# A change to a kernel

A Trainium2 kernel in raw Bass. Each change is traced through the code before it is run; then its result is given, and at the end why.

## The inputs

From the reference program:

~~~python
kernel_name = 'mk_cond_resid_d1_seqx_r4_ac04f9'
~~~

The reference program's inputs, by name, type and shape:

~~~text
x: float32 [32, 64, 1024]
cond_512: float32 [32, 128]
L0_cond_weights: float32 [4, 64, 64, 3]
L0_cond_biases: float32 [4, 64]
L0_cond_mod_w: float32 [4, 64, 128]
L0_cond_mod_b: float32 [4, 64]
~~~

## The kernel

This version passes the check below. Parts that the changes do not touch are left out, as marked.

~~~python
from contextlib import ExitStack
import concourse.bass as bass
from concourse import mybir
F32 = mybir.dt.float32
ACT = mybir.ActivationFunctionType
ALU = mybir.AluOpType
AX_X = mybir.AxisListType.X
P = 128
# ... lines 9 to 15 stand in the diff
    LAYERS, _, _, K = weights.shape
    STYLE = cond.shape[1]
    QUADS = B // 4
    SCALE2 = 1.0 / (C * K * K)
# ... lines 20 to 22 left out
    NR, NF, NH, NT = 5, 9, 7, 9
    EDGE = 4
# ... lines 25 to 27 left out
    ND, NI, NQ = 518, 258, 256
    LATE = 2
    NX, NO_T, NW = 4, 4, 2
    ctx = ExitStack()
    with ctx:
        def sb(name, shape, dt=F32):
            return ctx.enter_context(nc.sbuf_tensor(name, shape, dt))
        def ps(name, shape):
            return ctx.enter_context(nc.psum_tensor(name, shape, F32))
        def sem(name):
            return ctx.enter_context(nc.semaphore(name))
        def bufs(make, name, n, *a):
            return [make(f"{name}{s}", *a) for s in range(n)]
        ident = sb("ident", [P, P])
        ident2 = sb("ident2", [P, C])
        wn = sb("wn", [C, LAYERS, C, K])
# ... lines 44 to 55 left out
        wsumT = sb("wsumT", [C, LAYERS, C])
# ... lines 57 to 62 left out
        pvec = sb("pvec", [P, NPV, B // 2])
        cid2 = sb("cid2", [P, 12, C])
        cid1 = sb("cid1", [C, 8, C])
        coef = sb("coef", [C, len(BLUR), 1])
        prod = sb("prod", [C, K, len(BLUR), C])
# ... lines 68 to 73 stand in the diff
        sqrt_warm = sb("sqrt_warm", [P, 1])
        pe_warm = sb("pe_warm", [P, 256])
        y_st = sb("y_st", [P, 6, C])
        z_st = sb("z_st", [P, 3, P])
        o_st = sb("o_st", [P, 3, C])
        xe = sb("xe", [C, 2, B, WXE])
        xse = sb("xse", [C, 2, B, WXE])
        x0e = sb("x0e", [P, 2, B, WX0 + 1])
        ye = sb("ye", [P, 2, B, WY + 1])
        ze = sb("ze", [P, 2, B, WZ + 1])
        yc = sb("yc", [P, B])
        zc = sb("zc", [P, B])
        oe = sb("oe", [C, B, 2, EDGE])
# ... lines 87 to 89 left out
        dd_sb = sb("dd_sb", [P, 2, 2, 2, NI])
        dx_sb = bufs(sb, "dx_sb", 2, [P, 2, 2, NI])
        x3 = sb("x3", [P, 2, NI])
# ... lines 93 to 98 stand in the diff
        s_sb = sb("s_sb", [P, 2, NQ, 2])
        s_out = sb("s_out", [P, 2, NQ, 2])
        e_out = sb("e_out", [P, 2, NQ, 2])
        ot = bufs(sb, "ot", NO_T, [P, 2, L])
        p_c = bufs(ps, "p_c", 2, [P, 2, 512])
        p_k = ps("p_k", [P, 2, 512])
        p_h = ps("p_h", [P, 2, 512])
        p_x, p_y = p_c
        padded = sem("padded")
        warm_made = sem("warm_made")
        zeroed = sem("zeroed")
# ... lines 110 to 113 left out
        mw_loaded = sem("mw_loaded")
        cond_loaded = sem("cond_loaded")
        b_loaded = sem("b_loaded")
# ... lines 117 to 127 stand in the diff
        act_step = sem("act_step")
        sqrt_done = sem("sqrt_done")
        A_made = sem("A_made")
        R_done = sem("R_done")
# ... lines 132 to 137 stand in the diff
        T_ident = sem("T_ident")
        T_sums = sem("T_sums")
        d_made = sem("d_made")
        dd_made = sem("dd_made")
# ... lines 142 to 146 left out
        bc1_done = sem("bc1_done")
        bc3_done = sem("bc3_done")
        t_made = sem("t_made")
        s_made = sem("s_made")
        seeded = sem("seeded")
        e1_made = sem("e1_made")
        e3_made = sem("e3_made")
        y02_made = sem("y02_made")
        s_scaled = sem("s_scaled")
        e_scaled = sem("e_scaled")
# ... lines 157 to 159 left out
        y13_made = sem("y13_made")
        edge_put = sem("edge_put")
        edge_added = sem("edge_added")
        stored = bufs(sem, "stored", NO_T)
        def wait(eng, s, value):
            if value > 0:
                eng.wait_ge(s, value)
        def view(a, offset, dims):
            return bass.AP(a.tensor, a.offset + offset, [list(a.ap[0])] + [list(n) for n in dims])
        def col(v, n):
            return vec[:, v, n:n + 1]
        def pcol(v, n):
# ... lines 172 to 178 stand in the diff
                              pvec[:, W_ID, 2 * q:2 * q + 2].unsqueeze(2).to_broadcast([P, 2, C]), ALU.mult)\
                .then_inc(di_made, 1)
            eng.wait_ge(T_evac, 4 * (q + 1))
            eng.wait_ge(di_made, q + 1)
            w = Tw[q % NW][:, 4]
            eng.tensor_tensor(w, w, di_sb[:], ALU.add).then_inc(T_ident, 1)
        def sum_blocks(eng, q):
            w = Tw[q % NW]
            eng.wait_ge(T_ident, q + 1)
            eng.tensor_tensor(w[:, B_S:B_S + 4], w[:, 8:0:-2], w[:, 7:0:-2], ALU.add).then_inc(T_sums, 1)
            blk = 2 * C
            eng.wait_ge(T_sums, 3 * q + 1)
            eng.tensor_tensor(w[:, B_SS:B_SS + 2], w[:, B_S:B_S + 4:2], w[:, B_S + 1:B_S + 4:2], ALU.add).then_inc(T_sums, 1)
            a = w[:]
            eng.tensor_tensor(w[:, B_U:B_U + 4].rearrange("p (a b) j c -> p a b (j c)", b=2),
                              view(a, 8 * blk, ((-4 * blk, 2), (-blk, 2), (1, blk))),
                              view(a, 6 * blk, ((-4 * blk, 2), (-blk, 2), (1, blk))), ALU.add).then_inc(T_sums, 1)
        def make_dx(eng, q):
            eng.wait_ge(padded, NX)
            eng.wait_ge(x_loaded[q % NX], 32 * (q // NX + 1))
            wait(eng, bc2_done, q - 1)
            a = xin[q % NX][:]
            eng.tensor_tensor(dx_sb[q % 2][:], view(a, 1, ((XW, 2), (4, 2), (4, NI))),
                              view(a, 3, ((XW, 2), (0, 2), (4, NI))), ALU.subtract).then_inc(dx_made, 1)
        def bank_y02(h):
            return p_k if h else p_b
        def store_last(eng, h, j):
# ... lines 206 to 208 left out
            wait(eng, last_y02_i1, h)
            eng.wait_ge(edge_put, q + 1)
            n = L // 2
            eng.dma_start(out[4 * q + 2 * j:4 * q + 2 * j + 2, :, h * n:(h + 1) * n].rearrange("i c l -> c i l"),
                          ot[q % NO_T][j * C:(j + 1) * C, :, h * n:(h + 1) * n]).then_inc(stored[q % NO_T], 16)
        block = ctx.enter_context(nc.Block())
        @block.gpsimd
        def _(pool):
            pool.memset(ident[:], 0.0).then_inc(zeroed, 1)
            pool.wait_ge(zeroed, 1)
            pool.affine_select(out=ident[:], in_=ident[:], compare_op=ALU.not_equal, fill=1.0, base=0,
# ... lines 220 to 230 stand in the diff
            for dst, k in ((z_st[C:P, 0, 0:C], 0), (z_st[0:C, 1, 0:C], 1), (z_st[0:C, 1, C:P], 0),
                           (z_st[C:P, 1, 0:C], 2), (z_st[C:P, 1, C:P], 1), (z_st[0:C, 2, C:P], 2)):
                pool.tensor_copy(dst, w2T[:, k]).then_inc(made["z_st"], 1)
            pool.wait_ge(made["z_st"], 6)
            pool.wait_ge(made["yc"], 1)
            make_dx(pool, 0)
# ... lines 237 to 242 left out
            for k in range(K):
                pool.tensor_tensor(prod[:, k], wn[:, 1, :, k].unsqueeze(1).to_broadcast([C, n, C]),
                                   coef[:].to_broadcast([C, n, C]), ALU.mult).then_inc(blur_step, 1)
            pool.wait_ge(T_sums, 3)
            for k in range(K):
                pool.wait_ge(blur_step, K + k)
                pool.tensor_tensor(y_st[0:C, k:k + n], y_st[0:C, k:k + n], prod[:, k], ALU.add).then_inc(blur_step, 1)
            pool.wait_ge(blur_step, 2 * K)
            pool.tensor_copy(y_st[C:P, 4:6], y_st[0:C, 2:4]).then_inc(made["y_st"], 1)
# ... lines 252 to 266 left out
                pool.tensor_copy(x0e[C:P, :, :, 0:WX0], x0e[0:C, :, :, 1:WX0 + 1]).then_inc(made["x0e"], 1)
                pool.wait_ge(made["x0e"], 1)
            def finish_y():
                pool.wait_ge(made["e_read"], 4)
                add_offset(ye[:], V_SB1, WY)
                for rows, side, n in ((slice(0, C), 0, 1), (slice(C, P), 1, WY - 1)):
                    pool.tensor_tensor(ye[rows, side, :, n], ye[rows, side, :, n], vec[rows, V_SQ1, 0:B], ALU.add)\
                        .then_inc(made["ye"], 1)
                    pool.wait_ge(made["ye"], 2 if side else 1)
# ... lines 276 to 280 left out
            def finish_out():
                pool.wait_ge(made["e_read"], 8)
                for side in range(2):
                    d = oe[:, :, side, :]
                    first = 4 if side else 1
                    edge_step(pool.tensor_tensor(d, d, xe[:, side, :, first:first + EDGE], ALU.add))
                for h in range(2):
                    of = oe[:].rearrange("c (q j i) s e -> c q j (i s e)", j=2, i=2)[:, :, h]
                    pool.tensor_copy(oep[h * C:(h + 1) * C].rearrange("c (q i) s e -> c q (i s e)", i=2), of)\
                        .then_inc(made["oep"], 1)
            def put_edges(q):
                pool.wait_ge(made["oep"], 2)
                wait(pool, stored[q % NO_T], 32 * (q // NO_T))
                ends = view(ot[q % NO_T][:], 0, ((L, 2), (L - EDGE, 2), (1, EDGE)))
# ... lines 295 to 304 stand in the diff
                    add_ident(pool, q + 1)
# ... lines 306 to 311 stand in the diff
                        put_edges(r)
                if q >= LATE:
                    put_edges(q)
        @block.sync
        def _(sp):
            sp.dma_start(mwn[:], mod_w.rearrange("(t l) c s -> (l c) t s", t=2)).then_inc(mw_loaded, 16)
            sp.dma_start(wn[:], weights.rearrange("l o i k -> o l i k")).then_inc(w_loaded, 16)
            def load(q, j):
                wait(sp, x3_made, q - NX + 1)
                wait(sp, d_made, q - NX + 1)
                wait(sp, dx_made, q - NX + 1)
# ... lines 323 to 325 left out
            def store(q, j):
                sp.wait_ge(y02_made, 2 * q + 2)
                sp.wait_ge(y13_made, 2 * q + 2)
# ... lines 329 to 355 left out
        def _(pe):
# ... lines 357 to 368 left out
            def blurred_halves(l, bank, cid, n):
                for k in range(K):
                    for h in range(2):
                        b0 = 2 + h - k
                        ins = pe.matmul(bank[h * C:(h + 1) * C, 0:n * C], wn[:, l, :, k],
                                        cid[:, b0:b0 + 2 * n - 1:2, :], start=(k == 0), stop=(k == K - 1),
                                        skip_group_check=True)
                return ins
            def keep_busy(times):
                for _ in range(times):
                    pe.matmul(p_h[:, 1, 0:256], pe_warm[:, 0:P], pe_warm[:], start=True, stop=True)
# ... lines 380 to 402 left out
            def sums_turned(half):
# ... lines 404 to 406 left out
                ins.then_inc(put["wsumT"], 1)
            sums_turned(1)
            sums_turned(0)
            blurred_taps(p_h[:, 0], p_y[:, 0], 2).then_inc(put["FT"], 1)
            for half in (1, 0):
                pe.wait_ge(copied["wsumT"], 2 - half)
# ... lines 413 to 416 left out
                ins.then_inc(put["demod"], 1)
            pe.wait_ge(made["bias"], 1)
            keep_busy(1)
            for a in range(K):
                for h in range(2):
                    ins = pe.matmul(p_y[h * C:(h + 1) * C, 1, a * C:(a + 1) * C], wn[:, 3, :, K - 1 - a], ident[0:C, 0:C],
                                    start=True, stop=True)
            ins.then_inc(put["GT"], 1)
# ... lines 425 to 435 stand in the diff
                            rows = slice(j * C, (j + 1) * C)
                            ins = pe.matmul(bank[i * C:(i + 1) * C, j, b * C:(b + K) * C], V_st[rows, K - 1 - b, :],
# ... lines 438 to 447 stand in the diff
                    to = (f + par) // 2
                    for i in range(2):
                        rows = slice(i * C, (i + 1) * C)
                        for j in range(2):
                            ins = pe.matmul(p_k[j * C:(j + 1) * C, i, to * C:(to + n) * C], F_st[rows, f, :],
                                            R_sb[q % 2][rows, j, par::2], start=(f == 0), stop=(f == NF - 1),
# ... lines 454 to 460 stand in the diff
                    pe.wait_ge(R_evac, 4)
                if 2 <= q <= 3:
                    pe.wait_ge(made["e_read"], 2 * (q + 1))
                for k, first, n in ((2, 0, NH), (1, 1, NH), (0, 2, NH - 1)):
                    for i in range(2):
                        for j in range(2):
# ... lines 467 to 472 stand in the diff
                        ins = pe.matmul(p_k[i * C:(i + 1) * C, j, NH * C:(NH + 1) * C], W0_st[rows, 0, :],
                                        H_sb[rows, i, NH - 1], start=True, stop=True, skip_group_check=True)
                ins.then_inc(T_done, 1)
            def part(q, bank, blocks, moving, first=True):
                for n, blk in enumerate(blocks):
                    for i in range(2):
                        rows = slice(i * C, (i + 1) * C)
                        for j in range(2):
                            ins = pe.matmul(bank[j * C:(j + 1) * C, i], Tw[q % NW][rows, blk, j, :],
                                            moving(rows, j, n), start=(first and n == 0), stop=(n == len(blocks) - 1),
                                            skip_group_check=True)
                return ins
            def parity(bank, h):
                return bank[:, :, h::2]
            def half(bank, h):
                return bank[:, :, h * NQ:(h + 1) * NQ]
            def product_a2(q):
                pe.wait_ge(T_sums, 3 * q + 2)
                wait(pe, y02_made, 2 * q)
                pe.wait_ge(x3_made, q + 1)
                part(q, bank_a2(q)[:, :, 0:NQ], (B_SS, B_SS + 1, 0), lambda rows, j, n: x3[rows, j, n:n + NQ])\
                    .then_inc(a2_done, 1)
            def product_bc2(q):
# ... lines 496 to 498 left out
                elif q + 1 < QUADS:
                    pe.wait_ge(seeded, 2 * q)
# ... lines 501 to 504 left out
            def product_a13(q):
                pe.wait_ge(d_made, q + 1)
                wait(pe, seeded, 2 * q)
                pe.wait_ge(T_sums, 3 * (q + 1))
                def odd(of):
                    return lambda rows, j, n: d_sb[q % 2][rows, j, of, 1 + 2 * n:1 + 2 * n + 2 * NQ - 1:2]
                part(q, half(p_a, 0), (B_U, B_U + 2, 0), odd(0), first=(q == 0))
                part(q, half(p_a, 1), (B_U + 1, B_U + 3), odd(1), first=False).then_inc(a13_done, 1)
            def product_bc1(q, half=slice(0, NQ)):
                pe.wait_ge(dd_made, q + 1)
                pe.wait_ge(e1_made, q + 1 + (half.start > 0))
                def moving(s):
                    return lambda rows, j, n: dd_sb[rows, j, 0, s, n + half.start:n + half.stop]
                bank = bank_y02(half.start > 0)[:, :, 0:2 * (half.stop - half.start)]
# ... lines 519 to 531 stand in the diff
                pe.wait_ge(made["xse"], 2)
                pe.wait_ge(copied["w0T"], 1)
                for k in range(K):
                    for side in range(2):
                        ins = pe.matmul(p_y[side * C:(side + 1) * C, 0, 0:B * WX0], w0T[:, k, :],
                                        xse[:, side, :, k:k + WX0], start=(k == 0), stop=(k == K - 1),
                                        skip_group_check=True)
                ins.then_inc(put["x0e"], 1)
            def edge_y():
                pe.wait_ge(made["x0e"], 1)
                pe.wait_ge(made["y_st"], 1)
                pe.wait_ge(T_evac, 8)
                for k, rows in ((0, P), (2, C)):
                    c = 4 - 2 * k
                    ins = pe.matmul(p_e[:, 0:2 * B * WY], y_st[0:rows, c:c + 2, :].rearrange("p a c -> p (a c)"),
                                    x0e[0:rows, :, :, k:k + WY], start=(k == 0), stop=(k == 2))
                ins.then_inc(put["ye"], 1)
            def edge_z():
                pe.wait_ge(made["ye"], 2)
# ... lines 551 to 553 left out
                ins.then_inc(put["ze"], 1)
            def edge_out():
                pe.wait_ge(edge_added, 6)
                pe.wait_ge(T_evac, 12)
                for k in range(3):
                    for side in range(2):
                        ins = pe.matmul(p_e[side * C:(side + 1) * C, 0:B * EDGE], o_st[:, k, :],
                                        ze[:, side, :, k:k + EDGE], start=(k == 0), stop=(k == 2),
                                        skip_group_check=True)
                ins.then_inc(put["oe"], 1)
            pe.wait_ge(copied["V_st"], 2)
            pe.wait_ge(copied["wsumT"], 2)
            compose_R(0, p_k)
# ... lines 567 to 578 stand in the diff
            pe.wait_ge(made["z_st"], 6)
            pe.wait_ge(made["yc"], 1)
            for k in range(3):
                ins = pe.matmul(p_x[:, 1, 0:B], z_st[:, k, :], yc[:], start=(k == 0), stop=(k == 2))
            ins.then_inc(put["zc"], 1)
            compose_H(1)
            edge_x0()
            pe.wait_ge(made["zc"], 1)
            pe.wait_ge(copied["o_st"], 1)
            for k in range(3):
                for h in range(2):
                    ins = pe.matmul(p_y[h * C:(h + 1) * C, 1, 0:B], o_st[:, k, :], zc[:], start=(k == 0),
# ... lines 591 to 621 stand in the diff
                act.activation(o, a, ACT.Copy, scale=scale).then_inc(signal, 1)
            act.dma_start(cn[:], cond).then_inc(cond_loaded, 16)
            act.dma_start(bn[0:LAYERS], mod_b).then_inc(b_loaded, 16)
# ... lines 625 to 632 left out
            copy_taps(2, V_st, "V_st")
            act.wait_ge(put["styleT"], 1)
            copy(cT[:], p_x[:, 0, 2 * P:2 * P + B])
            copy(mwT[:], p_x[:, 0, 0:2 * P].rearrange("p (l c) -> p l c", c=C), copied["styleT"])
            for n, half in enumerate((1, 0)):
                of = slice(2 * half, 2 * half + 2)
                act.wait_ge(put["wsumT"], n + 1)
# ... lines 640 to 645 left out
            act.wait_ge(put["GT"], 1)
            copy(G_mv[:], p_y[:, 1, 0:K * C].rearrange("p (a c) -> p a c", c=C), copied["G_mv"])
            def make_A(q):
                wait(act, R_done, q - 1)
                for i in range(2):
# ... lines 651 to 657 stand in the diff
            def evac_H(q):
                act.wait_ge(H_done, q + 1)
                wait(act, T_done, q)
# ... lines 661 to 666 stand in the diff
                for j in range(2):
                    act.activation(Tw[q % NW][:, 8, j], p_k[:, j, NH * C:(NH + 1) * C], ACT.Copy,
                                   scale=pcol(W_S0, 2 * q + j)).then_inc(T_evac, 1)
                for j in range(2):
                    act.activation(Tw[q % NW][:, 0:8, j], p_h[:, j, 0:8 * C].rearrange("p (a c) -> p a c", c=C), ACT.Copy,
                                   scale=pcol(W_S0, 2 * q + j)).then_inc(T_evac, 1)
            def make_x3(q):
                act.wait_ge(padded, NX)
                act.wait_ge(x_loaded[q % NX], 32 * (q // NX + 1))
                wait(act, a2_done, q)
# ... lines 677 to 683 stand in the diff
                    for i in range(2):
                        act.activation(p_a[:, i].rearrange("p (w n) -> p w n", w=2),
# ... lines 686 to 692 stand in the diff
                act.wait_ge(done, q + 1)
                wait(act, stored[q % NO_T], 32 * (q // NO_T))
                n = 2 * NQ - 4
# ... lines 696 to 703 stand in the diff
            def finish_last_y02(h, i):
                q, n = QUADS - 1, NQ - 2
                act.wait_ge(bc1_done, q + 1 + h)
                wait(act, stored[q % NO_T], 32 * (q // NO_T))
                act.activation(ot[q % NO_T][:, i, 4 + h * 2 * n:4 + h * 2 * n + 2 * n - 1:2], bank_y02(h)[:, i, 2 - 2 * h:2 - 2 * h + n],
                               ACT.Identity, bias=pcol(W_C, 2 * q + i), scale=pcol(W_D3, 2 * q + i)).then_inc(last_y02, 1)
            act.wait_ge(made["e2"], 2)
            act.wait_ge(copied["G_mv"], 1)
            make_A(0)
            act.wait_ge(put["FT"], 1)
            copy(F_st[:, 0:NF:2], p_h[:, 0, 0:5 * C].rearrange("p (a c) -> p a c", c=C), copied["F_st"], 1.0 / 32)
            make_A(1)
            copy(F_st[:, 1:NF:2], p_y[:, 0, 0:4 * C].rearrange("p (a c) -> p a c", c=C), copied["F_st"], 1.0 / 32)
            act.wait_ge(made["e1"], 2)
            evac_R(0, p_k)
            act.wait_ge(put["w2T"], 1)
# ... lines 720 to 725 stand in the diff
            evac_H(0)
            act.wait_ge(put["oT"], 1)
            copy(o_st[:], p_y[:, 1, 0:3 * C].rearrange("p (a c) -> p a c", c=C), copied["o_st"], 0.125)
            make_x3(0)
            act.wait_ge(made["s0"], 2)
            evac_T(0)
# ... lines 732 to 757 stand in the diff
            store_last(act, 1, 1)
        @block.vector
        def _(dve):
            n_step = [0]
            n_made = {}
            last = [None]
# ... lines 764 to 772 left out
            def then():
                dve.wait_ge(*last[0])
            def tt(o, a, b, op, name=None):
                step(dve.tensor_tensor(o, a, b, op), name)
            def ts(o, a, s1, s2=None, op0=ALU.mult, op1=ALU.bypass, name=None):
                if s2 is None:
                    step(dve.tensor_scalar(o, a, s1, None, op0), name)
                else:
                    step(dve.tensor_scalar(o, a, s1, s2, op0, op1), name)
# ... lines 782 to 840 left out
            def make_d(q):
                dve.wait_ge(padded, NX)
                dve.wait_ge(x_loaded[q % NX], 32 * (q // NX + 1))
                wait(dve, a13_done, q - 1)
                wait(dve, dd_made, q - 1)
                a = xin[q % NX][:]
                dve.tensor_tensor(d_sb[q % 2][:], view(a, 0, ((XW, 2), (2, 2), (2, ND))),
# ... lines 848 to 857 stand in the diff
                for i in range(2):
                    dve.tensor_tensor(s_sb[:, i], p_b[:, i].rearrange("p (n h) -> p n h", h=2),
                                      t_sb[:, i].unsqueeze(2).to_broadcast([P, NQ, 2]), ALU.add).then_inc(s_made, 1)
            def make_e(q, w, bank, signal):
# ... lines 862 to 892 stand in the diff
                first = 4 + 2 * n
                dve.tensor_scalar(ot[q % NO_T][:, 1, first:first + 2 * n - 1:2], bank_y02(1)[:, 1, 0:n],
                                  pcol(W_D3, 2 * q + 1), pcol(W_C, 2 * q + 1), ALU.mult, ALU.add).then_inc(last_y02_i1, 1)
            def scale_edge(stage, p_stage, dst, scale, width):
                rows = dst.shape[0]
                dve.wait_ge(put[stage], 1)
# ... lines 899 to 906 left out
            def edge_out():
                dve.wait_ge(put["oe"], 1)
                for side in range(2):
                    tt(oe[:, :, side, :], one_below_the_other(p_h)(side, EDGE),
                       vec[0:C, V_D3, 0:B].unsqueeze(2).to_broadcast([C, B, EDGE]), ALU.mult, "e_read")
# ... lines 912 to 943 left out
            dve.wait_ge(put["zc"], 1)
# ... lines 945 to 948 left out
            dve.wait_ge(made["id"], 2)
            add_ident(dve, 0)
            sum_blocks(dve, 0)
            make_d(0)
            dve.wait_ge(zeroed, 7)
            scale_edge("x0e", one_below_the_other(p_y), x0e[0:C], V_A0, WX0)
            dve.wait_ge(made["d3"], 2)
            dve.wait_ge(put["oc"], 1)
            for h, rows in enumerate(halves):
                tt(pgj(W_C, h), gj(p_y[rows, 1, 0:B], h), pgj(W_D3, h), ALU.mult)
# ... lines 959 to 964 stand in the diff
                if q > 0:
                    make_dd(q)
                if q == 1:
                    scale_edge("ze", one_after_the_other, ze[:], V_E2, WZ)
                if 0 < q < QUADS - 1:
# ... lines 970 to 981 stand in the diff
    import numpy as _np
    import concourse.bacc as _bacc
    from concourse import mybir as _mybir
# ... lines 985 to 996 left out
~~~

## The check

Each version is built for the chip and then run in the instruction-level simulator with its race detector on. The run must end, and the outputs must be finite and agree with the reference within bounds. A version can fail by a data race, a semaphore race, a deadlock, NaN or inf, wrong values, a read of memory that it has not written, or a refusal by the build. The simulator fills memory that was never written with NaN and refuses most reads of bytes that still belong to an earlier tile.

## Change 1, to the kernel above

~~~diff
--- before.py
+++ after.py
@@ -9,7 +9,7 @@
 BLUR = (1, 3, 3, 1)
 BLURS = (1, 6, 15, 20, 15, 6, 1)
 V_A0, V_B0, V_E1, V_E2, V_D3, V_SB1, V_SB2, V_SQ1, NVEC = range(9)
-W_S0, W_E1, W_ID, W_E2, W_A0, W_D3, W_C, NPV = range(8)
+W_S0, W_E1, W_ID, W_E2, W_A0, W_D3, W_C, W_A6, W_A64, NPV = range(10)
 B_T, B_S, B_U, B_SS, NB = 0, 9, 13, 17, 19
 def modulated_conv_kernel(nc, x, cond, weights, biases, mod_w, mod_b, out):
     B, C, L = x.shape
@@ -68,6 +68,7 @@
         F_st = sb("F_st", [P, NF, C])
         V_st = sb("V_st", [P, K, C])
         W0_st = sb("W0_st", [P, K, C])
+        W1_st = sb("W1_st", [P, K, C])
         G_mv = sb("G_mv", [P, K, C])
         w0T = sb("w0T", [C, K, C])
         w2T = sb("w2T", [C, K, C])
@@ -93,6 +94,8 @@
         A_sb = bufs(sb, "A_sb", 2, [P, 2, K, C])
         R_sb = bufs(sb, "R_sb", 2, [P, 2, NR, C])
         H_sb = sb("H_sb", [P, 2, NH, C])
+        M_sb = sb("M_sb", [P, 2, 3, C])
+        w_sb = sb("w_sb", [P, 2, NH + 2, C])
         Tw = bufs(sb, "Tw", NW, [P, NB, 2, C])
         di_sb = sb("di_sb", [P, 2, C])
         t_sb = sb("t_sb", [P, 2, NQ])
@@ -117,11 +120,11 @@
         e_loaded = sem("e_loaded")
         x_loaded = bufs(sem, "x_loaded", NX)
         put = {n: sem(f"put_{n}") for n in ("styleT", "bias", "w2T", "w0T", "wsumT", "style", "demod",
-                                            "GT", "FT", "oT", "x0e", "ye", "ze", "oe", "yc", "zc", "oc")}
-        copied = {n: sem(f"copied_{n}") for n in ("styleT", "wsumT", "w0T", "G_mv", "V_st", "W0_st", "F_st", "w2T", "o_st")}
+                                            "GT", "FT", "oT", "w1T", "x0e", "ye", "ze", "oe", "yc", "zc", "oc")}
+        copied = {n: sem(f"copied_{n}") for n in ("styleT", "wsumT", "w0T", "G_mv", "V_st", "W0_st", "F_st", "w2T", "o_st", "W1_st")}
         made = {n: sem(f"made_{n}") for n in ("cid", "bias", "wsum", "style2", "s0", "dt", "e2", "e1", "a0", "vec", "y_st",
                                               "z_st", "zc", "xse", "x0e", "ye", "ze", "yc", "c", "oe", "oep", "e_read",
-                                              "id", "d3")}
+                                              "id", "d3", "a6")}
         coef_made = sem("coef_made")
         blur_step = sem("blur_step")
         dve_step = sem("dve_step")
@@ -132,6 +135,11 @@
         R_evac = sem("R_evac")
         H_done = sem("H_done")
         H_evac = sem("H_evac")
+        M_done = sem("M_done")
+        M_evac = sem("M_evac")
+        blurred = sem("blurred")
+        blurred_twice = sem("blurred_twice")
+        H_made = sem("H_made")
         T_done = sem("T_done")
         T_evac = sem("T_evac")
         di_made = sem("di_made")
@@ -172,7 +180,11 @@
             return pvec[:, v, n:n + 1]
         p_b, p_a = p_c
         def bank_a2(q):
-            return p_b if q + 1 < QUADS else p_k
+            return p_b if q + 1 < QUADS else p_h
+        def alone(q):
+            return q + 2 >= QUADS
+        def bank_bc3(q):
+            return p_a if not alone(q) else p_k if q + 2 == QUADS else p_h
         def add_ident(eng, q):
             wait(eng, T_ident, q)
             eng.tensor_tensor(di_sb[:], ident2[:].unsqueeze(1).to_broadcast([P, 2, C]),
@@ -220,11 +232,11 @@
                                pattern=[[-1, P]], channel_multiplier=1).then_inc(ident_made, 1)
             pool.wait_ge(ident_made, 1)
             pool.tensor_tensor(ident2[:], ident[:, 0:C], ident[:, C:P], ALU.add).then_inc(ident2_made, 1)
-            for t in (z_st, xe, x0e, ye, ze, y_st):
+            for t in (z_st, xe, x0e, ye, ze, y_st, w_sb):
                 pool.memset(t[:], 0.0).then_inc(zeroed, 1)
             for j, v in enumerate(BLUR):
                 pool.memset(coef[:, j], v / 4).then_inc(coef_made, 1)
-            pool.wait_ge(zeroed, 7)
+            pool.wait_ge(zeroed, 8)
             pool.wait_ge(coef_made, len(BLUR))
             pool.wait_ge(made["a0"], 2)
             pool.wait_ge(copied["w2T"], 1)
@@ -295,10 +307,6 @@
                 pool.tensor_copy(ends, oep[:, 2 * q:2 * q + 2]).then_inc(edge_put, 1)
             finish_x0()
             for q in range(QUADS):
-                if q == 0:
-                    pool.wait_ge(dd_made, 1)
-                if q + 1 < QUADS:
-                    make_dx(pool, q + 1)
                 if q == 1:
                     finish_z()
                 if q + 1 < QUADS:
@@ -306,6 +314,8 @@
                     sum_blocks(pool, q + 1)
                 if q == 0:
                     finish_y()
+                if q + 1 < QUADS:
+                    make_dx(pool, q + 1)
                 if q == LATE - 1:
                     finish_out()
                     for r in range(LATE):
@@ -425,11 +435,18 @@
             keep_busy(1)
             transposed(2, p_x[:, 0], 256).then_inc(put["w2T"], 1)
             transposed(0, p_x[:, 0], 0).then_inc(put["w0T"], 1)
-            keep_busy(1)
+            pe.wait_ge(made["dt"], 1)
+            for k in range(K):
+                for h in range(2):
+                    ins = pe.matmul(p_x[h * C:(h + 1) * C, 1, 288 + k * C:288 + (k + 1) * C], wn[:, 1, :, k], ident[0:C, 0:C],
+                                    start=True, stop=True)
+            ins.then_inc(put["w1T"], 1)
             def compose_R(q, bank):
                 pe.wait_ge(A_made, 2 * (q + 1))
-                if q > 1:
-                    pe.wait_ge(T_evac, 4 * q)
+                if q == 2:
+                    pe.wait_ge(H_evac, 4)
+                elif q > 2:
+                    pe.wait_ge(H_made, q - 2)
                 for b in range(K):
                     for i in range(2):
                         for j in range(2):
@@ -438,10 +455,21 @@
                                             A_sb[q % 2][rows, i], start=(b == 0), stop=(b == K - 1),
                                             skip_group_check=True)
                 ins.then_inc(R_done, 1)
+            def compose_M(q):
+                pe.wait_ge(copied["W1_st"], 1)
+                pe.wait_ge(R_evac, 2 * (q + 1))
+                pe.wait_ge(T_evac, 4 * q - 2)
+                for k in range(K):
+                    for i in range(2):
+                        rows = slice(i * C, (i + 1) * C)
+                        for j in range(2):
+                            ins = pe.matmul(p_k[j * C:(j + 1) * C, i, k * C:(k + NR) * C], W1_st[rows, k, :],
+                                            R_sb[q % 2][rows, j], start=(k == 0), stop=(k == K - 1), skip_group_check=True)
+                ins.then_inc(M_done, 1)
             def compose_H(q):
                 pe.wait_ge(R_evac, 2 * (q + 1))
                 if q > 0:
-                    pe.wait_ge(T_evac, 4 * q - 2)
+                    pe.wait_ge(T_evac, 2)
                 for f in range(NF):
                     par = f % 2
                     n = 3 - par
@@ -454,7 +482,10 @@
                                             skip_group_check=True)
                 ins.then_inc(H_done, 1)
             def compose_T(q):
-                pe.wait_ge(H_evac, 2 * (q + 1))
+                if q < 2:
+                    pe.wait_ge(H_evac, 2 * (q + 1))
+                else:
+                    pe.wait_ge(H_made, q - 1)
                 wait(pe, T_evac, 4 * q)
                 if q == 0:
                     pe.wait_ge(copied["W0_st"], 2)
@@ -467,6 +498,8 @@
                             rows = slice(j * C, (j + 1) * C)
                             pe.matmul(p_h[i * C:(i + 1) * C, j, first * C:(first + n) * C], W0_st[rows, k, :],
                                       H_sb[rows, i, 0:n], start=(k == 2), stop=(k == 0), skip_group_check=True)
+                if 0 < q < QUADS - 1:
+                    pe.wait_ge(R_evac, 2 * (q + 2))
                 for i in range(2):
                     for j in range(2):
                         rows = slice(j * C, (j + 1) * C)
@@ -519,13 +552,17 @@
                 part(q, parity(bank, 0), (8, 4, 0), moving(0), first=False)
                 part(q, parity(bank, 1), (6, 2), moving(1), first=False).then_inc(bc1_done, 1)
             def product_bc3(q):
-                last = q + 1 == QUADS
+                last = alone(q)
                 pe.wait_ge(dd_made, q + 1)
                 if not last:
                     pe.wait_ge(e3_made, q + 1)
-                bank = p_h if last else p_a
+                if q + 1 == QUADS:
+                    pe.wait_ge(seeded, 2 * q)
+                elif last:
+                    pe.wait_ge(T_evac, 4 * QUADS)
+                bank = bank_bc3(q)
                 part(q, parity(bank, 0), (7, 3), lambda rows, j, n: dd_sb[rows, j, 1, 0, n:n + NQ], first=last)
-                part(q, parity(bank, 1), (5, 1), lambda rows, j, n: dd_sb[rows, j, 1, 1, n:n + NQ], first=last)\
+                part(q, parity(bank, 1), (5, 1), lambda rows, j, n: dd_sb[rows, j, 1, 1, n:n + NQ], first=False)\
                     .then_inc(bc3_done, 1)
             p_e = p_h[:, 0]
             def edge_x0():
@@ -567,12 +604,13 @@
             pe.wait_ge(copied["F_st"], 2)
             pe.wait_ge(made["bias"], 1)
             compose_R(1, p_h)
+            compose_H(0)
+            pe.wait_ge(copied["W1_st"], 1)
             pe.wait_ge(made["vec"], 1)
             for k in range(K):
                 ins = pe.matmul(p_x[0:C, 1, 256:256 + B], wn[:, 1, :, k], vec[0:C, V_B0, 0:B], start=(k == 0),
                                 stop=(k == K - 1))
             ins.then_inc(put["yc"], 1)
-            compose_H(0)
             pe.wait_ge(copied["G_mv"], 1)
             blurred_halves(3, p_y[:, 1], cid1, 3).then_inc(put["oT"], 1)
             compose_T(0)
@@ -591,31 +629,33 @@
                                     stop=(k == 2), skip_group_check=True)
             ins.then_inc(put["oc"], 1)
             for q in range(QUADS):
-                product_a2(q)
-                if 0 < q < QUADS - 1:
-                    compose_H(q + 1)
                 if q == 1:
                     edge_z()
+                product_a2(q)
+                if q + 2 < QUADS:
+                    compose_R(q + 2, p_k)
+                if q + 1 < QUADS:
+                    compose_T(q + 1)
                 product_bc2(q)
                 if q == 0:
                     pe.wait_ge(made["e_read"], 2)
                     pe.wait_ge(made["c"], 2)
                 product_a13(q)
+                if q == 0:
+                    edge_y()
+                if q == 1:
+                    edge_out()
+                if q + 2 < QUADS:
+                    compose_M(q + 2)
+                if alone(q):
+                    product_bc3(q)
                 if q + 1 < QUADS:
-                    compose_T(q + 1)
-                if q + 1 == QUADS:
-                    product_bc3(q)
+                    product_bc1(q)
+                else:
                     for n in (0, NQ // 2):
                         product_bc1(q, slice(n, n + NQ // 2))
-                    break
-                product_bc1(q)
-                if q == 0:
-                    edge_y()
-                if q + 2 < QUADS:
-                    compose_R(q + 2, p_k)
-                if q == 1:
-                    edge_out()
-                product_bc3(q)
+                if not alone(q):
+                    product_bc3(q)
         @block.scalar
         def _(act):
             def copy(o, a, signal=act_step, scale=1.0):
@@ -651,7 +691,9 @@
                     act.activation(A_sb[q % 2][:, i], G_mv[:], ACT.Copy, scale=pcol(W_E2, 2 * q + i)).then_inc(A_made, 1)
             def evac_R(q, bank):
                 act.wait_ge(R_done, q + 1)
-                wait(act, H_done, q - 1)
+                wait(act, M_done, q - 3)
+                if 2 <= q < 4:
+                    act.wait_ge(H_done, q - 1)
                 for j in range(2):
                     act.activation(R_sb[q % 2][:, j], bank[:, j, 0:NR * C].rearrange("p (a c) -> p a c", c=C), ACT.Copy,
                                    scale=pcol(W_E1, 2 * q + j)).then_inc(R_evac, 1)
@@ -661,6 +703,13 @@
                 for i in range(2):
                     act.activation(H_sb[:, i], p_k[:, i, 0:NH * C].rearrange("p (a c) -> p a c", c=C), ACT.Copy,
                                    scale=pcol(W_A0, 2 * q + i)).then_inc(H_evac, 1)
+            def evac_M(q):
+                act.wait_ge(M_done, q - 1)
+                wait(act, H_made, q - 2)
+                for i in range(2):
+                    taps = p_k[:, i, 0:NH * C].rearrange("p (a c) -> p a c", c=C)
+                    for to, a in ((M_sb[:, i], taps[:, 0:5:2]), (w_sb[:, i, 2:7:4], taps[:, 0:7:6])):
+                        act.activation(to, a, ACT.Copy, scale=pcol(W_A0, 2 * q + i)).then_inc(M_evac, 1)
             def evac_T(q):
                 act.wait_ge(T_done, q + 1)
                 wait(act, bc3_done, q - NW + 1)
@@ -677,7 +726,9 @@
                 act.activation(x3[:], view(xin[q % NX][:], 3, ((XW, 2), (4, NI))), ACT.Copy).then_inc(x3_made, 1)
             def seed(q):
                 act.wait_ge(a2_done, q + 1)
-                wait(act, y13_made, 2 * q)
+                wait(act, e_scaled, 2 if q + 1 == QUADS else 0)
+                wait(act, e1_made, q)
+                wait(act, y13_made, 2 * q if q + 1 < QUADS else 0)
                 if q == 0:
                     act.activation(t_sb[:], p_b[:, :, 0:NQ], ACT.Copy).then_inc(t_made, 2)
                 else:
@@ -686,7 +737,8 @@
                                        bank_a2(q)[:, i, 0:NQ].unsqueeze(1).to_broadcast([P, 2, NQ]), ACT.Copy).then_inc(seeded, 1)
             def evac_s(q):
                 act.wait_ge(bc2_done, q + 1)
-                wait(act, e3_made, q)
+                wait(act, e3_made, min(q, QUADS - 2))
+                wait(act, e_scaled, 2 if q + 1 == QUADS else 0)
                 for i in range(2):
                     act.activation(s_sb[:, i].rearrange("p n h -> p (n h)"), p_b[:, i], ACT.Copy).then_inc(s_made, 1)
             def finish(q, par, bank, done, signal):
@@ -696,8 +748,8 @@
                 for i in range(2):
                     act.activation(ot[q % NO_T][:, i, 4 + par:4 + par + 2 * n - 1:2], bank[:, i, 2:2 + n], ACT.Identity,
                                    bias=pcol(W_C, 2 * q + i), scale=pcol(W_D3, 2 * q + i)).then_inc(signal, 1)
-            def scale_s():
-                q = QUADS - 1
+            def scale_s(q):
+                wait(act, e_scaled, 2 if q + 1 == QUADS else 0)
                 for i in range(2):
                     act.activation(s_out[:, i].rearrange("p n h -> p (n h)"), p_b[:, i], ACT.Identity,
                                    bias=pcol(W_C, 2 * q + i), scale=pcol(W_D3, 2 * q + i)).then_inc(s_scaled, 1)
@@ -720,6 +772,8 @@
             copy(w2T[:], p_x[0:C, 0, 256:256 + 3 * C].rearrange("p (k c) -> p k c", c=C), copied["w2T"])
             act.wait_ge(put["w0T"], 1)
             copy(w0T[:], p_x[0:C, 0, 0:3 * C].rearrange("p (k c) -> p k c", c=C), copied["w0T"])
+            act.wait_ge(put["w1T"], 1)
+            copy(W1_st[:], p_x[:, 1, 288:288 + 3 * C].rearrange("p (k c) -> p k c", c=C), copied["W1_st"], 1.0 / 32)
             evac_R(1, p_h)
             copy_taps(0, W0_st, "W0_st")
             act.wait_ge(made["a0"], 2)
@@ -732,26 +786,27 @@
             make_A(2)
             evac_H(1)
             for q in range(QUADS):
-                if q > 0:
+                if 0 < q < QUADS - 1:
                     finish(q - 1, 1, p_a, bc3_done, y13_made)
                 seed(q)
+                if q + 2 < QUADS:
+                    evac_R(q + 2, p_k)
+                if q + 1 < QUADS:
+                    evac_T(q + 1)
+                if q > 0:
+                    evac_s(q)
+                if alone(q):
+                    scale_s(q)
+                if q + 1 < QUADS:
+                    make_x3(q + 1)
                 if q + 3 < QUADS:
                     make_A(q + 3)
-                if 0 < q < QUADS - 1:
-                    evac_H(q + 1)
-                if q > 0:
-                    evac_s(q)
-                if q + 1 == QUADS:
-                    scale_s()
-                    break
-                if q + 1 < QUADS:
-                    make_x3(q + 1)
-                    evac_T(q + 1)
+                if q + 2 < QUADS:
+                    evac_M(q + 2)
                 if q == 0:
                     act.wait_ge(made["c"], 2)
-                finish(q, 0, p_b, bc1_done, y02_made)
-                if q + 2 < QUADS:
-                    evac_R(q + 2, p_k)
+                if q + 1 < QUADS:
+                    finish(q, 0, p_b, bc1_done, y02_made)
             finish_last_y02(0, 0)
             finish_last_y02(0, 1)
             finish_last_y02(1, 0)
@@ -848,10 +903,34 @@
                                   view(a, 1, ((XW, 2), (0, 2), (2, ND))), ALU.subtract).then_inc(d_made, 1)
             def make_dd(q):
                 dve.wait_ge(d_made, q + 1)
+                wait(dve, bc1_done, q)
                 wait(dve, bc3_done, q)
                 a = d_sb[q % 2][:]
                 dve.tensor_tensor(dd_sb[:].rearrange("p j t s n -> p (j t) s n"), view(a, 0, ((ND, 4), (2, 2), (2, NI))),
                                   view(a, 1, ((ND, 4), (0, 2), (2, NI))), ALU.subtract).then_inc(dd_made, 1)
+            def blur_M(q):
+                odd = [p_k[:, i, 0:NH * C].rearrange("p (a c) -> p a c", c=C)[:, 1:6:2] for i in range(2)]
+                even = [p_k[:, i, 0:NH * C].rearrange("p (a c) -> p a c", c=C)[:, 2:7:2] for i in range(2)]
+                n = 5 * (q - 2)
+                dve.wait_ge(M_evac, 4 * (q - 1))
+                dve.wait_ge(T_done, q)
+                for i in range(2):
+                    dve.scalar_tensor_tensor(out=w_sb[:, i, 3:6], in0=even[i], scalar=pcol(W_A0, 2 * q + i), in1=M_sb[:, i],
+                                             op0=ALU.mult, op1=ALU.add).then_inc(blurred, 1)
+                for i in range(2):
+                    dve.wait_ge(blurred, n + i + 1)
+                    dve.scalar_tensor_tensor(out=w_sb[:, i, 3:6], in0=odd[i], scalar=pcol(W_A6, 2 * q + i),
+                                             in1=w_sb[:, i, 3:6], op0=ALU.mult, op1=ALU.add).then_inc(blurred, 1)
+                dve.wait_ge(blurred, n + 4)
+                dve.scalar_tensor_tensor(out=H_sb[:], in0=w_sb[:, :, 1:NH + 1], scalar=14.0, in1=w_sb[:, :, 0:NH],
+                                         op0=ALU.mult, op1=ALU.add).then_inc(blurred, 1)
+                dve.wait_ge(blurred, n + 5)
+                dve.tensor_tensor(H_sb[:], H_sb[:], w_sb[:, :, 2:NH + 2], ALU.add).then_inc(blurred_twice, 1)
+                dve.wait_ge(blurred_twice, q - 1)
+                for i in range(2):
+                    ins = dve.scalar_tensor_tensor(out=H_sb[:, i, 2:5], in0=odd[i], scalar=pcol(W_A64, 2 * q + i),
+                                                   in1=H_sb[:, i, 2:5], op0=ALU.mult, op1=ALU.add)
+                ins.then_inc(H_made, 1)
             def add_t():
                 dve.wait_ge(bc2_done, 1)
                 dve.wait_ge(t_made, 2)
@@ -862,31 +941,48 @@
                 dve.wait_ge(a13_done, q + 1)
                 dve.wait_ge(s_made, 2 * (q + 1))
                 wait(dve, e1_made, w * (q + 1))
+                if alone(q):
+                    dve.wait_ge(s_scaled, 2)
                 dve.tensor_tensor(bank[:].rearrange("p i (n h) -> p i n h", h=2),
                                   p_a[:, :, w * NQ:(w + 1) * NQ].unsqueeze(3).to_broadcast([P, 2, NQ, 2]),
                                   s_sb[:], ALU.add).then_inc(signal, 1)
+            def scaled_e(q):
+                dve.wait_ge(s_scaled, 2 * (q - QUADS + 3))
+                wait(dve, y13_made, 2 * q if q + 1 == QUADS else 0)
+                for i in range(2):
+                    dve.scalar_tensor_tensor(out=e_out[:, i], in0=p_a[:, i, NQ:2 * NQ].unsqueeze(2).to_broadcast([P, NQ, 2]),
+                                             scalar=pcol(W_D3, 2 * q + i), in1=s_out[:, i], op0=ALU.mult, op1=ALU.add)\
+                        .then_inc(e_scaled, 1)
+            def finish_y13(q):
+                n = 2 * NQ - 4
+                dve.wait_ge(bc3_done, q + 1)
+                wait(dve, stored[q % NO_T], 32 * (q // NO_T))
+                for i in range(2):
+                    dve.wait_ge(e_scaled, i + 1)
+                    dve.scalar_tensor_tensor(out=ot[q % NO_T][:, i, 5:5 + 2 * n - 1:2], in0=bank_bc3(q)[:, i, 2:2 + n],
+                                             scalar=pcol(W_D3, 2 * q + i),
+                                             in1=e_out[:, i].rearrange("p n h -> p (n h)")[:, 2:2 + n],
+                                             op0=ALU.mult, op1=ALU.add).then_inc(y13_made, 1)
             def last_outputs():
                 q, n = QUADS - 1, NQ - 2
                 dve.wait_ge(a13_done, q + 1)
-                dve.wait_ge(s_scaled, 2)
+                dve.wait_ge(s_scaled, 4)
+                dve.wait_ge(y13_made, 2 * q)
                 for h in range(2):
                     m = NQ // 2
                     dve.wait_ge(s_made, 2 * (q + 1))
                     dve.tensor_tensor(bank_y02(h)[:, :, 0:NQ].rearrange("p i (n h) -> p i n h", h=2),
                                       p_a[:, :, h * m:(h + 1) * m].unsqueeze(3).to_broadcast([P, 2, m, 2]),
                                       s_sb[:, :, h * m:(h + 1) * m], ALU.add).then_inc(e1_made, 1)
-                for i in range(2):
-                    dve.scalar_tensor_tensor(out=e_out[:, i], in0=p_a[:, i, NQ:2 * NQ].unsqueeze(2).to_broadcast([P, NQ, 2]),
-                                             scalar=pcol(W_D3, 2 * q + i), in1=s_out[:, i], op0=ALU.mult, op1=ALU.add)\
-                        .then_inc(e_scaled, 1)
+                scaled_e(q)
                 dve.wait_ge(bc3_done, QUADS)
                 wait(dve, stored[q % NO_T], 32 * (q // NO_T))
                 for h in range(2):
                     for i in range(2):
-                        dve.wait_ge(e_scaled, i + 1)
+                        dve.wait_ge(e_scaled, 2 + i + 1)
                         first = 5 + h * 2 * n
                         dve.scalar_tensor_tensor(out=ot[q % NO_T][:, i, first:first + 2 * n - 1:2],
-                                                 in0=p_h[:, i, 2 + h * n:2 + (h + 1) * n], scalar=pcol(W_D3, 2 * q + i),
+                                                 in0=bank_bc3(q)[:, i, 2 + h * n:2 + (h + 1) * n], scalar=pcol(W_D3, 2 * q + i),
                                                  in1=e_out[:, i].rearrange("p n h -> p (n h)")[:, 2 + h * n:2 + (h + 1) * n],
                                                  op0=ALU.mult, op1=ALU.add).then_inc(last_y13, 1)
                 dve.wait_ge(bc1_done, QUADS + 1)
@@ -959,6 +1055,8 @@
             then()
             for h, rows in enumerate(halves):
                 ts(pvec[rows, W_C], pvec[rows, W_C], bias[rows, 3:4], None, ALU.add, name="c")
+            ts(pvec[:, W_A6], pvec[:, W_A0], 6.0, name="a6")
+            ts(pvec[:, W_A64], pvec[:, W_A0], -64.0, name="a6")
             make_dd(0)
             add_t()
             for q in range(QUADS):
@@ -970,12 +1068,20 @@
                     make_d(q + 1)
                 if q + 1 < QUADS:
                     make_e(q, 0, p_b, e1_made)
+                if not alone(q):
                     make_e(q, 1, p_a, e3_made)
                 if q == 0:
-                    make_d(1)
                     scale_edge("ye", one_after_the_other, ye[:], V_E1, WY)
+                    dve.wait_ge(made["a6"], 2)
                 if q == 1:
                     edge_out()
+                if q + 2 < QUADS:
+                    blur_M(q + 2)
+                if q == 0:
+                    make_d(1)
+                if q + 2 == QUADS:
+                    scaled_e(q)
+                    finish_y13(q)
             last_outputs()
 _INS = ["x", "cond_512", "L0_cond_weights", "L0_cond_biases", "L0_cond_mod_w", "L0_cond_mod_b"]
 def kernel(**inputs):
~~~

### Trace

1. Hunks in order.
- Constants: `W_A6`, `W_A64` enlarge `pvec`. New SBUF: `W1_st`, `M_sb`, `w_sb`. New semaphores: `w1T`, `W1_st`, `a6`, `M_done`, `M_evac`, `blurred`, `blurred_twice`, `H_made`.
- `bank_a2` uses p_h for the last quad. `alone` and `bank_bc3` send bc3 of the last two quads to p_k and p_h.
- Pool: `w_sb` zeroed, `zeroed` wait 8, `make_dx` later, one `dd_made` wait removed.
- PE: W1 transposes into p_x[:,1]; `compose_M`; new waits in R, H, T; `product_bc3` start flags; loop reordered.
- ACT: `W1_st` copy, `evac_M`, changed waits in `evac_R`, `seed`, `evac_s`, `scale_s`; loop reordered.
- DVE: `make_dd` wait, `blur_M`, `scaled_e`, `finish_y13`, revised `last_outputs`.

2. Sizes. yc uses p_x columns 256:256+B and w1T starts at 288, consistent with B=32, C=64 and QUADS=8, used below. w1T ends at 288+192=480, inside a 512-column bank. Added SBUF is 768+1536+4608+128 bytes per partition, about 7 KiB; the total cannot be formed.

3. w1T. Does anything still read p_x[:,1] when PE writes it? PE waits `made["dt"], 1`, and the earlier demod lines and their bank are left out, so that is not decided here. Afterwards ACT copies after `put["w1T"]`, and the yc matmul waits `copied["W1_st"]`, so that pair is ordered.

4. Is the blur algebra right? M has 7 taps. `evac_M` puts taps 0 and 6 into w[2], w[6]; M_sb holds taps 0,2,4. `blur_M` forms w3=M0+6M1+M2, w4=M2+6M3+M4, w5=M4+6M5+M6. Then H[j]=14w[j+1]+w[j]+w[j+2].
- H0=M0. H1=15M0+6M1+M2.
- H2=15M0+84M1+15M2+6M3+M4, and -64M1 gives 20M1.
- H3 likewise becomes 1,6,15,20,15,6,1.

This equals BLURS decimated by two, and `to = (f + par) // 2` is that decimation. W1 and F both carry 1/32. Values agree.

5. Who writes w[0,1,7,8]? The pool memset, the eighth `zeroed` increment. DVE waits only 7. However, pool waits 8 before making z_st; PE waits `made["z_st"], 6` before the loop; evac_M waits `M_done`, and blur_M waits `M_evac`. The zeroes precede every use. `W_A6` is guarded by `made["a6"], 2`.

6. Counters of blur_M. At q=2: `M_evac` 4 (two i, two copies), n=0, `blurred` 1..5, `blurred_twice` 1, `H_made` 1. At q=7: `M_evac` 24, n=25, `blurred_twice` 6, `H_made` 6. Each RAW step waits on its producer. H_sb is overwritten after `T_done` q, its last reader T(q-1). M_sb and w_sb are reused after `H_made` q-2. The STT operands have one PSUM input each, or two SBUF inputs starting at partition 0. Clean.

7. p_k traffic, first trip (q=0).
- R(2) waits `H_evac` 4; T(0)'s block was read before compose_H(1) by `T_evac` 2.
- T(1) writes block 7 of the same bank after `R_evac` 6, so ACT is not reading it.
- M(2) waits `R_evac` 6 and `T_evac` 6, the two p_k reads of T(1).
- evac_M and blur_M then read in turn by `M_evac`.

Middle trip (q=3): R(5) waits `H_made` 3, i.e. blur_M(4); T(4) waits `H_made` 3 and `R_evac` 12; M(5) waits `T_evac` 18. The columns of M that k=0 does not write find bits cleared by its start, since `first_mm` clears the whole bank on the written quadrants (the Trainium skill, PSUM page).

8. R_sb reuse. evac_R(2), (3) wait H_done 1, 2; evac_R(4) waits `M_done` 1, which is M(2), the reader of slot 0. evac_R(7) waits 4, which is M(5). Correct.

9. Can the reordered loop lock up? q=0:
- PE: a2, R(2), T(1), bc2, a13, edge_y, M(2), bc1, bc3.
- ACT: seed, evac_R(2), evac_T(1), make_x3(1), make_A(3), evac_M(2), finish.
- DVE: e1, e3, ye, blur_M(2), make_d(1).
- Pool: idents and sums for quad 1, finish_y, make_dx(1); edge_y supplies its read after a13.

bc1 waits e1, issued before blur_M; nothing up to M(2) needs make_d(1). At q=1 edge_z uses ye from pool's first trip, and T(2)'s `e_read` 6 follows from DVE's ze scaling, after make_dd(1), whose `bc1_done` 1 and `bc3_done` 1 come from trip 0. T(3) needs `e_read` 8, produced in trip 1. No cycle in the printed lines.

10. Quad 6. bc3(6) goes to p_k after `T_evac` 32, and H_made 6 was met by T(7), so all readers are finished. `alone` makes make_e(6,0) wait `s_scaled` 2 before overwriting p_b, so scale_s(6) has read it. Now bc3 precedes bc1: make_dd(7) therefore needs `bc1_done` 7, and it waits both that and `bc3_done` 7.

11. Do the semaphores keep their totals? e3_made ends at 6, and evac_s waits min(q,6). y13_made is 12 from ACT (quads 0..5) and 14 after DVE. Can DVE's two stand in for ACT's? finish_y13(6) needs bc3(6), behind a13(6), behind seed(6), behind finish(5,1); no. s_scaled reaches 4; e_scaled 2 then 4, with `2 + i + 1` in the last outputs.

12. Quad 7. a2(7) fills p_h, empty since bc3(6) waited T_evac 32. seed(7) writes p_a after `e_scaled` 2 and `e1_made` 7, the two remaining readers of quad 6's p_a. bc3(7) overwrites p_h after `seeded` 14 (two each for quads 1..7). scale_s(7) waits `e_scaled` 2 before reusing s_out; scaled_e(7) waits `y13_made` 14 before reusing e_out.

13. Accumulating onto DVE data. bc1(7) adds in p_k with no start, so the bits must be set, since VectorE writes neither set nor clear them (same page). bc3(6) wrote both parities, 512 columns, so they are. In bc3, parity 0's start clears parity 1's bits too; with `first=False`, parity 1's first block overwrites and the second adds. Dropping the second start is sound. DVE's e1 write into p_k follows finish_y13(6) by `y13_made` 14.

14. Pool's removed `dd_made` wait: make_dx still waits `padded`, `x_loaded` and `bc2_done`, which cover its input and destination. evac_T(7) waits `bc3_done` 6; the Tw slot's last reader is bc3(5), issued after bc1(5). Safe.

15. Weighing. No fault was met. The riskiest access is bc3(6) in p_k followed by e1 there, closed by `pe.wait_ge(T_evac, 4 * QUADS)` and `dve.wait_ge(y13_made, 2 * q)`. What remains open is the left-out reader of p_x[:,1] around `made["dt"]`, where a bank conflict is conceivable, and the SBUF total. The forecast is a pass.

Verdict before the run: it passes the check (chance of passing: 80 in 100).

### Result

The version passed the check. It also gave the right result on a Trainium2 chip.

## Why change 1 passed

A near version failed with a data race:

~~~text
RaceCondition: Single-core race (core 0)
WRITE(dd_sb) without proper synchronization with prior op READ(dd_sb) which is PE instruction #1053, but this WRITE is only synchronized with PE instructions through #1052.
Prior Instruction I-1607 :  PE Matmult wait:S[e1_made]>=7 out=[dt.float32@p_c0_set:[[1024, 64], [2, 256]]] in=[dt.float32@dd_sb_set:[[2064, 64], [1, 256]], dt.float32@Tw0_set+1024:[[2432, 64], [1, 64]]] start_tensor_calc=False stop_tensor_calc=False tile_size=(64, 64) tile_position=(0, 0) 
[cut]
~~~

From that version to this one:

~~~diff
--- before.py
+++ after.py
@@ -563,5 +563,5 @@
                 bank = bank_bc3(q)
                 part(q, parity(bank, 0), (7, 3), lambda rows, j, n: dd_sb[rows, j, 1, 0, n:n + NQ], first=last)
-                part(q, parity(bank, 1), (5, 1), lambda rows, j, n: dd_sb[rows, j, 1, 1, n:n + NQ], first=last)\
+                part(q, parity(bank, 1), (5, 1), lambda rows, j, n: dd_sb[rows, j, 1, 1, n:n + NQ], first=False)\
                     .then_inc(bc3_done, 1)
             p_e = p_h[:, 0]
@@ -904,4 +904,5 @@
             def make_dd(q):
                 dve.wait_ge(d_made, q + 1)
+                wait(dve, bc1_done, q)
                 wait(dve, bc3_done, q)
                 a = d_sb[q % 2][:]
@@ -967,4 +968,5 @@
                 dve.wait_ge(a13_done, q + 1)
                 dve.wait_ge(s_scaled, 4)
+                dve.wait_ge(y13_made, 2 * q)
                 for h in range(2):
                     m = NQ // 2
~~~

The easiest place to break is the reuse of `dd_sb`, which has one buffer for all quads. `product_bc1` and `product_bc3` both read it. In the old loop every quad that a later `make_dd` follows issued bc1 before bc3. `wait(dve, bc3_done, q)` therefore covered both, because the Trainium skill's TensorE page says matmuls complete in program order. Only the last quad ran bc3 first, and no `make_dd` came after it.

The change makes `alone(q)` true for quad 6 as well, so PE issues `product_bc3(6)` and then `product_bc1(6)`. `bc3_done` at 7 now says nothing about bc1(6). The added `wait(dve, bc1_done, q)` makes `make_dd(7)` wait for 7 there too.

The near version lacks that line. Its message names the prior READ(dd_sb) as a PE Matmult with `wait:S[e1_made]>=7`. That is the threshold `q + 1` of `product_bc1` at q=6, and its output p_c0 is `p_b`, the bank of quad 6's bc1. The DVE write was ordered only through PE #1052, while the read is #1053. This fits a `bc3_done` increment on the last matmul of bc3(6), immediately before bc1(6).

The deciding rule comes from the code and the message: a wait must cover the last reader in the new issue order.

The trace in hindsight. The forecast was right. Step 10 decided it: it saw that "bc3 precedes bc1" in quad 6, gave both thresholds as 7, and found both waits in `make_dd`. That is exactly the missing order that the near version's message reports.



Step 15 ranked a different access, e1 in p_k after bc3(6), as the riskiest; the message shown concerns `dd_sb`. Steps 3 and 15 left the earlier reader of p_x[:,1] open because those lines are omitted. The pass shows no reported conflict there and the chip run gave the right result, but neither shows the ordering line. Step 2's open space total is settled, since the kernel built.

To carry over. When a change swaps two readers of a single-buffered tile, check every overwrite that waits on only one of their semaphores. That wait protects both only if its reader is still issued last.
